# A change to a kernel

A Trainium2 kernel in raw Bass. Each change is traced through the code before it is run; then its result is given, and at the end why.

## The inputs

The reference program's inputs, by name, type and shape:

~~~text
x: float32 [3327, 512]
adj: int32 [3327, 3327]
L0_gnn_w_self: float32 [512, 512]
L0_gnn_w_neigh: float32 [512, 512]
L1_gnn_W: float32 [512, 512]
L1_gnn_a: float32 [256, 1]
L2_gnn_W_lin: float32 [512, 512]
L2_gnn_attn_w: float32 [128]
L3_gnn_W_self: float32 [512, 512]
L3_gnn_b_self: float32 [512]
L3_gnn_W_nb: float32 [512, 512]
L3_gnn_b_nb: float32 [512]
L3_gnn_W_comb: float32 [1024, 512]
L3_gnn_b_comb: float32 [512]
~~~

## The kernel

This version passes the check below. Parts that the changes do not touch are left out, as marked.

~~~python
import concourse.bass as bass
from concourse import mybir
from contextlib import ExitStack
P = 128
N, D = 3327, 512
T = (N + P - 1) // P
NP = T * P
TAIL = N - (T - 1) * P
SPLIT = 120
K = D // P
HALF = NP // 2
CT = 4
CW = CT * P
NCH = (T + CT - 1) // CT
CH = [(0, 7), (7, 6), (13, 7), (20, 6)]
SLOPE = 0.2
# ... lines 17 to 22 stand in the diff
ACT = mybir.ActivationFunctionType
AX = mybir.AxisListType
class Chain:
    def __init__(self, eng, sem, per_step=0, step=0):
        self.eng, self.sem, self.at, self.per, self.n = eng, sem, step * per_step, per_step, 0
    def __call__(self, ins):
        self.n += 1
        ins.then_inc(self.sem, 1)
        self.eng.wait_ge(self.sem, self.at + self.n)
    def done(self):
        assert self.n == self.per, (self.n, self.per)
def warm(t):
    return not isinstance(t, int) or t >= 2
def in_pairs(eng, n, body):
    body(0, 0)
    body(1, 1)
    last = n - 2 + n % 2 if n % 2 == 0 else n - 1
    with eng.Fori(2, last - 1, 2) as t:
        body(t, 0)
        body(t + 1, 1)
    for t in range(last, n):
        body(t, t % 2)
def in_fours(eng, n, body):
    assert n % 4 == 2
    body(0, 0)
    body(1, 1)
    with eng.Fori(2, n - 4, 4) as s:
        for i in range(4):
            body(s + i, (2 + i) % 4)
    for s in range(n - 4, n):
        body(s, s % 4)
def skewed(eng, body):
    for j in range(-2, 2):
        body(j, j % 2)
    with eng.Fori(2, T - 5, 2) as j:
# ... lines 58 to 63 left out
def weights_block(nc, w, scr, ident, ones):
    with ExitStack() as ctx:
        def sb(name, shape, dt=F32):
            return ctx.enter_context(nc.sbuf_tensor("w_" + name, shape, dt))
        def sem(name):
            return ctx.enter_context(nc.semaphore("w_" + name))
# ... lines 70 to 74 left out
        fold = [sb(f"fold{i}", [P, K, D]) for i in range(2)]
# ... lines 76 to 78 left out
        bias = sb("bias", [P, D])
# ... lines 80 to 82 left out
        ps = [ctx.enter_context(nc.psum_tensor(f"w_ps{i}", [P, D], F32)) for i in range(2)]
        loaded, consts, matrix_done, bank_read, chain = (
            sem("loaded"), sem("consts"), sem("matrix_done"), sem("bank_read"), sem("chain"))
# ... lines 86 to 89 left out
        block = ctx.enter_context(nc.Block())
        @block.sync
        def _(sp):
# ... lines 93 to 100 left out
            with nc.allow_non_contiguous_dma("two bias vectors laid over partitions"):
                sp.dma_start(bcol[:, 0, :], w["L3_gnn_b_self"].rearrange("(k p) -> p k", p=P)).then_inc(loaded, 16)
                sp.dma_start(bcol[:, 1, :], w["L3_gnn_b_nb"].rearrange("(k p) -> p k", p=P)).then_inc(loaded, 16)
                for t0 in range(0, NP, NP // 2):
                    n = min(NP // 2, N - t0)
                    sp.dma_start(scr["x0"][t0:t0 + n], w["x"][t0:t0 + n, 0:1].rearrange("a b -> (a b)")).then_inc(stored, 16)
            sp.wait_ge(bank_read, 2 * K)
            sp.dma_start(scr["w0t"], trans[names[0]][:]).then_inc(stored, 16)
            sp.dma_start(scr["w2t"], trans[names[1]][:]).then_inc(stored, 16)
            sp.wait_ge(bank_read, 4 * K + 2 * K + 2)
            sp.dma_start(scr["fold"][0], fold[0][:]).then_inc(stored, 16)
            sp.dma_start(scr["fold"][1], fold[1][:]).then_inc(stored, 16)
            sp.dma_start(scr["bias"], bias[:]).then_inc(stored, 16)
            sp.dma_start(scr["nrow"], nrow[:]).then_inc(stored, 16)
            sp.wait_ge(stored, 8 * 16)
        @block.gpsimd
        def _(pool):
            pc = Chain(pool, pool_chain)
            pc(nc.gpsimd.memset(ident[:], 0.0))
            pc(nc.gpsimd.affine_select(out=ident[:], in_=ident[:], compare_op=ALU.not_equal, fill=1.0,
                                       base=0, pattern=[[-1, P]], channel_multiplier=1))
            nc.gpsimd.memset(ones[:], 1.0).then_inc(consts, 1)
        @block.tensor
        def _(pe):
            pe.wait_ge(consts, 1)
            m = 0
            for i, n in enumerate(names):
                pe.wait_ge(mat_in[i], 16)
                for k in range(K):
                    if m >= 2:
                        pe.wait_ge(bank_read, m - 1)
                    for o in range(K):
                        last = nc.tensor.transpose(ps[m % 2][:, o * P:(o + 1) * P],
# ... lines 134 to 138 left out
            for i, n in enumerate(names[2:]):
                for f in range(K):
                    pe.wait_ge(bank_read, m - 1)
                    for c in range(K):
                        last = nc.tensor.matmul(ps[m % 2][:], trans[n][:, c, f * P:(f + 1) * P],
# ... lines 144 to 157 left out
        def _(dve):
            link = Chain(dve, chain)
            m = 0
            for n in names:
                for k in range(K):
                    dve.wait_ge(matrix_done, m + 1)
                    nc.vector.tensor_copy(trans[n][:, k, :], ps[m % 2][:]).then_inc(bank_read, 1)
# ... lines 165 to 174 left out
            for i in range(2):
                for f in range(K):
                    dve.wait_ge(matrix_done, m + 1)
                    nc.vector.tensor_copy(fold[i][:, f, :], ps[m % 2][:]).then_inc(bank_read, 1)
                    m += 1
            dve.wait_ge(matrix_done, m + 1)
            nc.vector.tensor_tensor(bias[:], ps[m % 2][:], bcomb[:], ALU.add).then_inc(bank_read, 1)
            m += 1
            dve.wait_ge(matrix_done, m + 1)
            nc.vector.tensor_copy(nrow[:], ps[m % 2][:]).then_inc(bank_read, 1)
def layer0_block(nc, x, adj, w, scr, ident, adjT, h, scores, degree, hmean, ones):
    H, d = 4, 128
    with ExitStack() as ctx:
        def sb(name, shape, dt=F32):
            return ctx.enter_context(nc.sbuf_tensor("l0_" + name, shape, dt))
        def pb(name, shape, dt=F32):
            return ctx.enter_context(nc.psum_tensor("l0_" + name, shape, dt))
        def sem(name):
            return ctx.enter_context(nc.semaphore("l0_" + name))
# ... lines 194 to 201 left out
        xin = [sb(f"xin{i}", [P, D]) for i in range(2)]
        xT = sb("xT", [P, K, P])
# ... lines 204 to 210 left out
        st = sb("st", [P, 6])
        spacer = sb("spacer", [P, 1])
        mv = sb("mv", [P, 2])
        ve = sb("ve", [P, 1])
        sd = sb("sd", [P, 1])
        rstd = sb("rstd", [P, 1])
        tp = [pb(f"tp{i}", [P, 1024], BF16) for i in range(2)]
        p_x, p_y, p_x1, p_h = pb("px", [P, D]), pb("py", [P, D]), pb("px1", [P, D]), pb("ph", [P, D])
        prod = pb("prod", [P, 2 * D])
        consts_in, x0_in, sum_done, prod_ready, score_done = (
            sem("consts_in"), sem("x0_in"), sem("sum_done"), sem("prod_ready"), sem("score_done"))
        pads_zero, last_pad = sem("pads_zero"), sem("last_pad")
        rows_in = [sem(f"rows_in{i}") for i in range(2)]
        x_in = [sem(f"x_in{i}") for i in range(2)]
        ident_ready, chain = sem("ident_ready"), sem("chain")
        conv_done, tp_done, cols_ready = sem("conv_done"), sem("tp_done"), sem("cols_ready")
        px_done, xT_ready, y_done = sem("px_done"), sem("xT_ready"), sem("y_done")
        s_ready, y_read, res_done, var_ready, std_ready, x1_ready = (
            sem("s_ready"), sem("y_read"), sem("res_done"), sem("var_ready"), sem("std_ready"), sem("x1_ready"))
# ... lines 230 to 232 left out
        hsum_done, hmean_done, rstd_ready = sem("hsum_done"), sem("hmean_done"), sem("rstd_ready")
        adj_t = adj[0:(T - 1) * P, :].rearrange("(t p) c -> t p c", p=P)
        x_t = x[0:(T - 1) * P, :].rearrange("(t p) c -> t p c", p=P)
        x1_t = scr["x1"].rearrange("(t p) c -> t p c", p=P)
        tail = (T - 1) * P
        block = ctx.enter_context(nc.Block())
        @block.sync
        def _(sp):
            for dst, src in ((w0, scr["w0t"]), (w1, w["L1_gnn_W"].rearrange("(k p) c -> p k c", p=P)),
                             (avec, w["L1_gnn_a"].rearrange("a b -> (a b)").partition_broadcast(P)),
                             (nrow, scr["nrow"])):
                sp.dma_start(dst[:], src).then_inc(consts_in, 16)
            sp.dma_start(x0row[:, 0:N], scr["x0"][0:N].partition_broadcast(P)).then_inc(x0_in, 16)
            def body(t, b):
                edge = isinstance(t, int) and t == T - 1
                for hf in range(2):
# ... lines 249 to 252 left out
                    if edge:
                        sp.wait_ge(last_pad, hf + 1)
                        for lo, hi in ((0, SPLIT), (SPLIT, TAIL)):
                            sp.dma_start(rows[hf][lo:hi, 0:width],
                                         adj[tail + lo:tail + hi, at]).then_inc(rows_in[hf], 16)
# ... lines 258 to 261 left out
            def features(t, b):
                if warm(t):
                    sp.wait_ge(res_done, t - 1)
                if isinstance(t, int) and t == T - 1:
                    sp.wait_ge(last_pad, 3)
                    for lo, hi in ((0, SPLIT), (SPLIT, TAIL)):
                        sp.dma_start(xin[b][lo:hi, :], x[tail + lo:tail + hi, :]).then_inc(x_in[b], 16)
                else:
                    sp.dma_start(xin[b][:], x_t[t]).then_inc(x_in[b], 16)
# ... lines 271 to 273 left out
        def _(pool):
# ... lines 275 to 285 left out
            def body(t, b):
                if not (isinstance(t, int) and t == 0):
                    late(t - 1, 1 - b)
# ... lines 289 to 293 left out
        def _(pe):
            pe.wait_ge(consts_in, 64)
            pe.wait_ge(ident_ready, 1)
            def columns(t, hf):
                pe.wait_ge(conv_done, 2 * t + hf + 1)
                for c in (2 * hf, 2 * hf + 1):
                    if c >= 2 or not (isinstance(t, int) and t == 0):
                        pe.wait_ge(cols_ready, 4 * t + c - 1)
# ... lines 302 to 306 left out
            def transpose0(t, b):
                pe.wait_ge(x_in[b], 8 * (t - b) + 16 + (16 if isinstance(t, int) and t == T - 1 else 0))
                if not (isinstance(t, int) and t == 0):
                    pe.wait_ge(xT_ready, t)
                for k in range(K):
                    last = nc.tensor.transpose(p_x[:, k * P:(k + 1) * P], xin[b][:, k * P:(k + 1) * P], ident[:])
                last.then_inc(px_done, 1)
            def project0(t):
                pe.wait_ge(xT_ready, t + 1)
# ... lines 316 to 334 left out
            def body(j, b):
                if exists(j + 1):
                    columns(j + 1, 0)
                if exists(j - 1):
                    transpose1(j - 1, 1 - b)
                if exists(j):
                    project0(j)
                if exists(j + 1):
                    columns(j + 1, 1)
                    transpose0(j + 1, 1 - b)
                if exists(j - 1):
                    project1(j - 1)
            skewed(pe, body)
            pe.wait_ge(hsum_done, T + 1)
            nc.tensor.matmul(p_y[:], ones[:], hsum[:], start=True, stop=True).then_inc(hmean_done, 1)
        @block.scalar
        def _(act):
            def convert(t, b, hf):
                edge = 16 if isinstance(t, int) and t == T - 1 else 0
                act.wait_ge(rows_in[hf], 16 * t + 16 + edge)
                if not (isinstance(t, int) and t == 0):
                    act.wait_ge(tp_done, 4 * (t - 1) + 2 * (hf + 1))
                elif hf == 0:
                    act.wait_ge(pads_zero, 1)
                if hf == 0 and warm(t):
                    act.wait_ge(s_ready, 2 * (t - 1))
                nc.scalar.activation(rows_bf[hf][:], rows[hf][:], ACT.Copy,
                                     accum_out=deg2[b][:, hf:hf + 1]).then_inc(conv_done, 1)
            def release(t, hf):
                act.wait_ge(conv_done, 2 * t + hf + 1)
                act.sem_inc(rows_free[hf], 1)
            def columns(t, hf):
                for c in (2 * hf, 2 * hf + 1):
                    act.wait_ge(tp_done, 4 * t + c + 1)
                    j0, n = CH[c]
                    nc.scalar.copy(adjT[:, j0:j0 + n, bass.ds(t * P, P)],
                                   tp[c % 2][:, 0:n * P].rearrange("p (n c) -> p n c", c=P)).then_inc(cols_ready, 1)
            def turned0(t):
                act.wait_ge(px_done, t + 1)
                if not (isinstance(t, int) and t == 0):
                    act.wait_ge(y_done, t)
                nc.scalar.copy(xT[:].rearrange("p k c -> p (k c)"), p_x[:]).then_inc(xT_ready, 1)
# ... lines 377 to 381 left out
            def root(t):
                act.wait_ge(var_ready, t + 1)
                nc.scalar.activation(sd[:], ve[:], ACT.Sqrt).then_inc(std_ready, 1)
# ... lines 385 to 410 left out
        def _(dve):
            nc.vector.tensor_copy(identb[:], ident[:]).then_inc(ident_ready, 1)
            def sums(t, hf):
# ... lines 414 to 450 left out
            def norm(t, b):
                first = isinstance(t, int) and t == 0
                link = Chain(dve, chain, 2, t)
                res = x1[b]
# ... lines 455 to 471 left out
            def scale(t, b):
                res = x1[b]
# ... lines 474 to 478 left out
            def body(j, b):
                if exists(j + 2):
                    sums(j + 2, 0)
                if exists(j - 2):
                    head_scores(j - 2)
                if exists(j + 2):
                    sums(j + 2, 1)
                if exists(j):
                    norm(j, b)
                if exists(j + 2):
                    degrees(j + 2, b)
                if exists(j):
                    scale(j, b)
                if isinstance(j, int) and j == T - 3:
                    nc.vector.memset(xin[1][96:P, :], 0.0).then_inc(last_pad, 1)
            skewed(dve, body)
            head_scores(T - 1)
class Attention:
    def __init__(self, nc, ctx, tag, H, x_old, x_new, rho_rows, ident, h, scores, extra, mean):
        self.nc, self.ctx, self.tag, self.H, self.d = nc, ctx, tag, H, D // H
# ... lines 499 to 502 left out
        self.parts = [(i, min(P, H * T - i)) for i in range(0, H * T, P)]
        sb, sem = self.sb, self.sem
        self.Bj, self.qj, self.rho = sb("Bj", [P, T, H]), sb("qj", [P, T, H]), sb("rho", [P, H, T])
        self.smax, self.smax_all = sb("smax", [P, H]), sb("smax_all", [P, H])
        self.rden = sb("rden", [P, CT, H])
        self.xin = [sb(f"xin{i}", [P, D]) for i in range(2)]
        self.z, self.rl = sb("z", [P, D]), sb("rl", [P, D])
        self.e = sb("e", [P, D]) if mean is not None else None
        self.mone, self.mhalf, self.epsc = sb("mone", [P, 1]), sb("mhalf", [P, 1]), sb("epsc", [P, 1])
        self.sm, self.nm, self.ss, self.var, self.rstd, self.shift = (
            sb(n, [P, 1]) for n in ("sm", "nm", "ss", "var", "rstd", "shift"))
# ... lines 514 to 517 left out
        self.x_in = [sem(f"x_in{i}") for i in range(2)]
# ... lines 519 to 522 left out
                             "var_ready", "rstd_ready", "tile_done", "act_chain"))
    def sb(self, name, shape, dt=F32):
        return self.ctx.enter_context(self.nc.sbuf_tensor(self.tag + name, shape, dt))
    def sem(self, name):
        return self.ctx.enter_context(self.nc.semaphore(self.tag + name))
    def vector_factors(self, dve):
        nc, H, scores = self.nc, self.H, self.scores
        link = Chain(dve, self.chain)
# ... lines 531 to 614 left out
    def scalar_tile(self, act, c, i):
# ... lines 616 to 618 left out
        link = Chain(act, self.act_chain, 4, n)
        if not (isinstance(n, int) and n < 2):
            act.wait_ge(self.x_out[b], 8 * (n - b))
        act.dma_start(x[:], self.x_in_t[n]).then_inc(self.x_in[b], 16)
        if self.mean is not None:
            act.wait_ge(self.z_ready, 2 * n + 2)
# ... lines 625 to 627 left out
            nc.scalar.activation(e[:], e[:], ACT.Relu, scale=-1.0, bias=1.0).then_inc(self.elu_ready, 1)
# ... lines 629 to 632 left out
        nc.scalar.activation(self.var[:], self.ss[:], ACT.Identity, bias=self.epsc[:],
                             scale=1.0 / D).then_inc(self.var_ready, 1)
        act.wait_ge(self.rstd_ready, n + 1)
        link(nc.scalar.activation(self.shift[:], self.nm[:], ACT.Identity, scale=self.rstd[:]))
        nc.scalar.activation(x[:], x[:], ACT.Identity, bias=self.shift[:], scale=self.rstd[:]).then_inc(self.tile_done, 1)
# ... lines 638 to 643 left out
def chunk_tiles(c):
    return T - CT * (NCH - 1) if isinstance(c, int) and c == NCH - 1 else CT
def attention1_block(nc, scr, ident, adjT, h, scores, empty, hmean):
# ... lines 647 to 649 left out
    with ExitStack() as ctx:
        A = Attention(nc, ctx, "a1_", H, scr["x1"], scr["x2"], scr["rho"], ident, h, scores, empty, hmean)
# ... lines 652 to 654 left out
        acc = [[ctx.enter_context(nc.psum_tensor(f"a1_acc{s}_{k}", [P, D], F32)) for k in range(2)]
# ... lines 656 to 659 left out
        block = ctx.enter_context(nc.Block())
        @block.sync
        def _(sp):
            A.sync_rho(sp)
            def chunk(c, cb):
                w = chunk_tiles(c)
                for head in range(H):
                    if not (isinstance(c, int) and c == 0 and head < 2):
                        sp.wait_ge(w_ready, T * (H * c + head - 1))
                    sp.dma_start(rho_b[head % 2][:, 0:w * P],
                                 scr["rho"][bass.ds(head * T + CT * c, w), :].rearrange("a b -> (a b)")
                                 .partition_broadcast(P)).then_inc(rho_in[head % 2], 16)
            for c in range(NCH):
                chunk(c, c % 2)
        @block.vector
        def _(dve):
            dve.sem_inc(w_free, W)
            A.vector_factors(dve)
            A.vector_rho(dve, p_rho)
            def chunk(c, cb):
                w = chunk_tiles(c) * P
                for head in range(H):
                    dve.wait_ge(rho_in[head % 2], 32 * c + 16 * (head // 2) + 16)
                    def step(j, b):
                        b = (b + T * head) % W
                        n = T * (H * c + head) + j
                        dve.wait_ge(w_free, n + 1)
                        nc.vector.scalar_tensor_tensor(
                            out=wgt[b][:, 0:w], in0=rho_b[head % 2][:, 0:w],
                            scalar=A.qj[:, bass.ds(j, 1), head],
                            in1=adjT[:, bass.ds(j, 1), bass.ds(CW * c, w)].rearrange("p a c -> p (a c)"),
                            op0=ALU.max, op1=ALU.mult).then_inc(w_ready, 1)
# ... lines 692 to 694 left out
        def _(pe):
            A.tensor_rho(pe, p_rho)
            def chunk(c, cb):
                w = chunk_tiles(c)
                for head in range(H):
                    bank = acc[head % 2]
                    def step(j, b):
# ... lines 702 to 704 left out
                        first, end = isinstance(j, int) and j == 0, isinstance(j, int) and j == T - 1
# ... lines 706 to 720 left out
        def _(pool):
            A.pool_scale(pool)
            def chunk(c, cb):
                pool.wait_ge(att_ready, H * c + H)
                A.pool_denominators(pool, att[cb], c)
                for i in range(chunk_tiles(c)):
                    A.pool_tile(pool, att[cb], c, i)
            in_pairs(pool, NCH, chunk)
        @block.scalar
        def _(act):
# ... lines 731 to 747 left out
def attention2_block(nc, scr, ident, adjT, h, scores, padrow):
    H, d = 8, 64
    Q = 4
    with ExitStack() as ctx:
        A = Attention(nc, ctx, "a2_", H, scr["x2"], scr["x3"], scr["rho"], ident, h, scores, padrow, None)
# ... lines 753 to 755 left out
        sums = A.sb("sums", [P, 3, CW])
        acc = [[ctx.enter_context(nc.psum_tensor(f"a2_acc{s}_{k}", [P, CW], F32)) for k in range(3)]
# ... lines 758 to 762 left out
        block = ctx.enter_context(nc.Block())
        @block.sync
        def _(sp):
            A.sync_rho(sp)
            by_head = scr["rho"].rearrange("(h t) p -> h (t p)", h=H)
            def chunk(c, cb):
                w = chunk_tiles(c) * P
                for q in range(2):
                    if not (isinstance(c, int) and c == 0):
                        sp.wait_ge(w_ready, 2 * T * (2 * c + q - 1))
                    sp.dma_start(rho_b[q][:, :, 0:w],
                                 by_head[q * Q:(q + 1) * Q, bass.ds(CW * c, w)].partition_broadcast(P)
                                 ).then_inc(rho_in[q], 16)
            for c in range(NCH):
                chunk(c, c % 2)
        @block.vector
        def _(dve):
            A.vector_factors(dve)
            A.vector_rho(dve, back[0])
            def chunk(c, cb):
                w = chunk_tiles(c) * P
                for q in range(2):
                    dve.wait_ge(rho_in[q], 16 * c + 16)
                    def step(j, b):
                        n = T * (2 * c + q) + j
                        if not (isinstance(n, int) and n < 2):
                            dve.wait_ge(w_used, n - 1)
                        for k in range(Q):
                            last = nc.vector.scalar_tensor_tensor(
                                out=wgt[b][:, k, 0:w], in0=rho_b[q][:, k, 0:w],
                                scalar=A.qj[:, bass.ds(j, 1), q * Q + k],
                                in1=adjT[:, bass.ds(j, 1), bass.ds(CW * c, w)].rearrange("p a c -> p (a c)"),
                                op0=ALU.max, op1=ALU.mult)
                            if k % 2 == 1:
                                last.then_inc(w_ready, 1)
# ... lines 798 to 800 left out
        def _(pe):
# ... lines 802 to 850 left out
            pe.wait_ge(sums_ready, 2 * NCH)
            for i in range(chunk_tiles(NCH - 1)):
                transposes(NCH - 1, 1, i)
        @block.gpsimd
        def _(pool):
            A.pool_scale(pool)
            def chunk(c, cb):
                pool.wait_ge(att_ready, 2 * CT * c + 2 * chunk_tiles(c))
                A.pool_denominators(pool, att, c)
                for i in range(chunk_tiles(c)):
                    A.pool_tile(pool, att, c, i)
            in_pairs(pool, NCH, chunk)
        @block.scalar
        def _(act):
            A.scalar_exps(act)
            def copy_out(c, q):
                w = chunk_tiles(c)
                act.wait_ge(w_used, T * (2 * c + q + 1))
                if not (isinstance(c, int) and c == 0 and q == 0):
                    act.wait_ge(back_done, 2 * CT * c + w * q)
                for k in range(3):
                    last = nc.scalar.copy(sums[:, k, 0:w * P], acc[q][k][:, 0:w * P])
                last.then_inc(sums_ready, 1)
                if q == 0 and not (isinstance(c, int) and c == 0):
                    act.wait_ge(A.r_ready, CT * c)
                for i in range(w):
                    act.wait_ge(back_done, 2 * CT * c + w * q + i + 1)
                    nc.scalar.copy(att[:, i, q * Q:(q + 1) * Q, 0:d],
                                   back[i % 2][:, 0:2 * P].rearrange("p (h d) -> p h d", d=d))
                    nc.scalar.copy(att[:, i, q * Q:(q + 1) * Q, d],
                                   back[i % 2][:, 2 * P:3 * P].rearrange("p (h d) -> p h d", d=32)[:, :, 0]
                                   ).then_inc(att_ready, 1)
            def chunk(c, cb):
                copy_out(c, 0)
                copy_out(c, 1)
                for i in range(chunk_tiles(c)):
                    A.scalar_tile(act, c, i)
            in_pairs(act, NCH, chunk)
            A.stored(act)
def project2_block(nc, scr, attn_w, ident, h, scores):
    H, d = 8, 64
    with ExitStack() as ctx:
        def sb(name, shape, dt=F32):
            return ctx.enter_context(nc.sbuf_tensor("p2_" + name, shape, dt))
        def pb(name):
            return ctx.enter_context(nc.psum_tensor("p2_" + name, [P, D], F32))
        def sem(name):
            return ctx.enter_context(nc.semaphore("p2_" + name))
# ... lines 899 to 901 left out
        xin = [sb(f"xin{i}", [P, D]) for i in range(2)]
        xT = [sb(f"xT{i}", [P, K, P]) for i in range(2)]
        p_x, p_h = ([pb(f"{n}{i}") for i in range(2)] for n in ("px", "ph"))
        consts_in, px_done, xT_ready, h_done, h_ready, prod_ready, score_done = (
            sem("consts_in"), sem("px_done"), sem("xT_ready"), sem("h_done"), sem("h_ready"),
            sem("prod_ready"), sem("score_done"))
        x_in = [sem(f"x_in{i}") for i in range(2)]
        x_t = scr["x2"].rearrange("(t p) c -> t p c", p=P)
        block = ctx.enter_context(nc.Block())
        @block.sync
        def _(sp):
            sp.dma_start(w2[:], scr["w2t"]).then_inc(consts_in, 16)
            sp.dma_start(avec[:], attn_w.partition_broadcast(P)).then_inc(consts_in, 16)
            def body(t, b):
                if warm(t):
                    sp.wait_ge(px_done, t - 1)
                sp.dma_start(xin[b][:], x_t[t]).then_inc(x_in[b], 16)
            in_pairs(sp, T, body)
        @block.gpsimd
        def _(pool):
            nc.gpsimd.memset(h[:, :, :, d:d + 1], 1.0)
        @block.tensor
        def _(pe):
            pe.wait_ge(consts_in, 32)
            def transposes(t, b):
                pe.wait_ge(x_in[b], 8 * (t - b) + 16)
                if warm(t):
                    pe.wait_ge(xT_ready, t - 1)
                for k in range(K):
                    last = nc.tensor.transpose(p_x[b][:, k * P:(k + 1) * P], xin[b][:, k * P:(k + 1) * P], ident[:])
                last.then_inc(px_done, 1)
            def project(t, b):
                pe.wait_ge(xT_ready, t + 1)
                if not (isinstance(t, int) and t < 2):
                    pe.wait_ge(h_ready, t - 1)
                for k in range(K):
                    last = nc.tensor.matmul(p_h[b][:], xT[b][:, k, :], w2[:, k, :], start=(k == 0), stop=(k == K - 1))
                last.then_inc(h_done, 1)
            def body(t, b):
                transposes(t, b)
                if not (isinstance(t, int) and t == 0):
                    project(t - 1, 1 - b)
            in_pairs(pe, T, body)
            project(T - 1, 1)
        @block.vector
        def _(dve):
            def body(t, b):
                dve.wait_ge(px_done, t + 1)
                if warm(t):
                    dve.wait_ge(h_done, t - 1)
                nc.vector.tensor_copy(xT[b][:].rearrange("p k c -> p (k c)"), p_x[b][:]).then_inc(xT_ready, 1)
                if warm(t):
                    head_scores(t - 2)
            def head_scores(t):
                dve.wait_ge(h_ready, t + 1)
                for k in range(2):
                    nc.vector.tensor_tensor(prod[:, k * D:(k + 1) * D].rearrange("p (h d) -> p h d", d=d),
                                            h[:, t, :, 0:d],
                                            avec[:, k * d:(k + 1) * d].unsqueeze(1).to_broadcast([P, H, d]),
                                            ALU.mult).then_inc(prod_ready, 1)
                dve.wait_ge(prod_ready, 2 * t + 2)
                nc.vector.reduce_sum(scores[:, t, 0:2 * H], prod[:].rearrange("p (h d) -> p h d", d=d),
                                     AX.X).then_inc(score_done, 1)
                dve.wait_ge(score_done, t + 1)
            dve.wait_ge(consts_in, 32)
            in_pairs(dve, T, body)
            head_scores(T - 2)
            head_scores(T - 1)
        @block.scalar
        def _(act):
            def body(t, b):
                act.wait_ge(h_done, t + 1)
                nc.scalar.copy(h[:, t, :, 0:d], p_h[b][:].rearrange("p (h d) -> p h d", d=d)).then_inc(h_ready, 1)
# ... lines 975 to 1027 stand in the diff
                        pe.wait_ge(xT_ready, t - 1)
# ... lines 1029 to 1091 stand in the diff
        tail = (T - 1) * P
# ... lines 1093 to 1112 stand in the diff
            sp.wait_ge(o_out[0], 16 * (T // 2))
# ... lines 1114 to 1174 stand in the diff
        return nc.dram_tensor(name, shape, F32, kind="Internal").ap()
# ... lines 1176 to 1182 stand in the diff
        ident = sb("ident", [P, P])
        ones = sb("ones", [P, P])
        weights_block(nc, w, scr, ident, ones)
        degree = sb("degree", [P, T])
        padrow = sb("padrow", [P, T])
        empty = sb("empty", [P, T])
        adjT = sb("adjT", [P, T, NP], U8)
        with ExitStack() as c2:
            hbuf = c2.enter_context(nc.sbuf_tensor("hbuf", [P, T * (D + 8)], F32))
            scores = c2.enter_context(nc.sbuf_tensor("scores", [P, T, 16], F32))
            h1 = hbuf[:, 0:T * (D + 4)].rearrange("p (t h d) -> p t h d", t=T, h=4)
            h2 = hbuf[:].rearrange("p (t h d) -> p t h d", t=T, h=8)
            hmean = c2.enter_context(nc.sbuf_tensor("hmean", [P, D], F32))
            layer0_block(nc, x, adj, w, scr, ident, adjT, h1, scores, degree, hmean, ones)
            pad_block(nc, padrow, empty, degree, ident)
            attention1_block(nc, scr, ident, adjT, h1, scores, empty, hmean)
            project2_block(nc, scr, w["L2_gnn_attn_w"], ident, h2, scores)
            attention2_block(nc, scr, ident, adjT, h2, scores, padrow)
        layer3_block(nc, out, scr, ident, adjT, degree)
def pad_block(nc, padrow, empty, degree, ident):
    with ExitStack() as ctx:
        zeroed = ctx.enter_context(nc.semaphore("pad_zeroed"))
        block = ctx.enter_context(nc.Block())
        @block.vector
        def _(dve):
            nc.vector.tensor_scalar(empty[:], degree[:], 0.0, None, ALU.is_equal)
            nc.vector.memset(padrow[:], 0.0).then_inc(zeroed, 1)
            dve.wait_ge(zeroed, 1)
            nc.vector.tensor_copy(padrow[:, T - 1:T], ident[:, P - 1:P])
_INS = ['x', 'adj', 'L0_gnn_w_self', 'L0_gnn_w_neigh', 'L1_gnn_W', 'L1_gnn_a', 'L2_gnn_W_lin', 'L2_gnn_attn_w',
        'L3_gnn_W_self', 'L3_gnn_b_self', 'L3_gnn_W_nb', 'L3_gnn_b_nb', 'L3_gnn_W_comb', 'L3_gnn_b_comb']
def kernel(**inputs):
# ... lines 1215 to 1220 left out
    for name in _INS:
        a = _np.ascontiguousarray(inputs[name])
        arrays[f"in_{name}_dram"] = a
        aps[name] = nc.dram_tensor(f"in_{name}_dram", a.shape, _mybir.dt.from_np(a.dtype), kind="ExternalInput").ap()
# ... lines 1225 to 1228 left out
~~~

## The check

Each version is built for the chip and then run in the instruction-level simulator with its race detector on. The run must end, and the outputs must be finite and agree with the reference within bounds. A version can fail by a data race, a semaphore race, a deadlock, NaN or inf, wrong values, a read of memory that it has not written, or a refusal by the build. The simulator fills memory that was never written with NaN and refuses most reads of bytes that still belong to an earlier tile.

## Change 1, to the kernel above

~~~diff
--- before.py
+++ after.py
@@ -17,6 +17,7 @@
 EPS = 1e-5
 F32 = mybir.dt.float32
 BF16 = mybir.dt.bfloat16
+F32R = mybir.dt.float32r
 I32 = mybir.dt.int32
 U8 = mybir.dt.uint8
 ALU = mybir.AluOpType
@@ -975,53 +976,61 @@
             in_pairs(act, T, body)
 def layer3_block(nc, out, scr, ident, adjT, degree):
     with ExitStack() as ctx:
-        def sb(name, shape, dt=F32):
-            return ctx.enter_context(nc.sbuf_tensor("l3_" + name, shape, dt))
-        def pb(name, ctx=ctx):
-            return ctx.enter_context(nc.psum_tensor("l3_" + name, [P, D], F32))
         def sem(name):
             return ctx.enter_context(nc.semaphore("l3_" + name))
-        parts = sb("parts", [P, T, 3, D], BF16)
         x_t = scr["x3"].rearrange("(t p) c -> t p c", p=P)
         z_t = scr["z"].rearrange("(t p) c -> t p c", p=P)
-        with ExitStack() as c2:
-            def sb2(name, shape, dt=F32):
-                return c2.enter_context(nc.sbuf_tensor("l3_" + name, shape, dt))
-            wf = [sb2(f"wf{i}", [P, K, D]) for i in range(2)]
-            bias = sb2("bias", [P, D])
-            xin = [sb2(f"xin{i}", [P, D]) for i in range(2)]
-            xT = [sb2(f"xT{i}", [P, K, P]) for i in range(2)]
-            zt = [sb2(f"zt{i}", [P, D]) for i in range(2)]
-            r1, r2 = sb2("r1", [P, D]), sb2("r2", [P, D])
-            p_x, p_z, p_y = ([pb(f"{n}{i}", c2) for i in range(2)] for n in ("px", "pz", "py"))
-            consts_in, px_done, xT_ready, zy_done, z_ready, y_ready, r1_ready, mid_ready, r2_ready = (
-                sem("consts_in"), sem("px_done"), sem("xT_ready"), sem("zy_done"), sem("z_ready"),
-                sem("y_ready"), sem("r1_ready"), sem("mid_ready"), sem("r2_ready"))
-            hi_ready = sem("hi_ready")
-            x_in = [sem(f"x_in{i}") for i in range(2)]
-            z_out = [sem(f"z_out{i}") for i in range(2)]
-            block = c2.enter_context(nc.Block())
+        consts_in, w_nb_in, px_done, xT_ready, zmm_done, z_ready, ymm_done, hi_ready, lo_ready = (
+            sem("consts_in"), sem("w_nb_in"), sem("px_done"), sem("xT_ready"), sem("zmm_done"),
+            sem("z_ready"), sem("ymm_done"), sem("hi_ready"), sem("lo_ready"))
+        x_in, z_out, xT_out, xT_in = ([sem(f"{n}{i}") for i in range(2)]
+                                      for n in ("x_in", "z_out", "xT_out", "xT_in"))
+        c2 = ExitStack()
+        w_nb = c2.enter_context(nc.sbuf_tensor("l3_w_nb", [P, K, D], F32, side="right"))
+        xT2 = [c2.enter_context(nc.sbuf_tensor(f"l3_xT2_{i}", [P, K, P], F32, side="right")) for i in range(2)]
+        with ExitStack() as c1:
+            def sb1(name, shape):
+                return c1.enter_context(nc.sbuf_tensor("l3_" + name, shape, F32))
+            def pb1(name):
+                return [c1.enter_context(nc.psum_tensor(f"l3_{name}{i}", [P, D], F32)) for i in range(2)]
+            xin, zt = [sb1(f"xin{i}", [P, D]) for i in range(2)], [sb1(f"zt{i}", [P, D]) for i in range(2)]
+            xT = [sb1(f"xT{i}", [P, K, P]) for i in range(2)]
+            bias, w_self = sb1("bias", [P, D]), sb1("w_self", [P, K, D])
+            p_x, p_z = pb1("px"), pb1("pz")
+            block = c1.enter_context(nc.Block())
             @block.sync
             def _(sp):
-                for i in range(2):
-                    sp.dma_start(wf[i][:], scr["fold"][i]).then_inc(consts_in, 16)
+                sp.dma_start(w_self[:], scr["fold"][0]).then_inc(consts_in, 16)
                 sp.dma_start(bias[:], scr["bias"]).then_inc(consts_in, 16)
-                def body(t, b):
+                def load_x(t, b):
                     if warm(t):
                         sp.wait_ge(px_done, t - 1)
                     sp.dma_start(xin[b][:], x_t[t]).then_inc(x_in[b], 16)
-                in_pairs(sp, T, body)
+                    if isinstance(t, int) and t == 1:
+                        sp.dma_start(w_nb[:], scr["fold"][1]).then_inc(w_nb_in, 16)
+                    if warm(t):
+                        store_xT(t - 2, b)
+                def store_xT(t, b):
+                    sp.wait_ge(xT_ready, t + 1)
+                    sp.dma_start(scr["x3T"][t], xT[b][:]).then_inc(xT_out[b], 16)
+                in_pairs(sp, T, load_x)
+                store_xT(T - 2, 0)
+                store_xT(T - 1, 1)
+                for t in range(2):
+                    sp.wait_ge(xT_out[t], 16)
+                    sp.dma_start(xT2[t][:], scr["x3T"][t]).then_inc(xT_in[t], 16)
             @block.gpsimd
             def _(pool):
-                def body(t, b):
+                def store(t, b):
                     pool.wait_ge(z_ready, t + 1)
                     pool.dma_start(z_t[t], zt[b][:]).then_inc(z_out[b], 16)
-                in_pairs(pool, T, body)
+                in_pairs(pool, T, store)
                 for b in range(2):
                     pool.wait_ge(z_out[b], 16 * (T // 2))
+                    pool.wait_ge(xT_out[b], 16 * (T // 2))
             @block.tensor
             def _(pe):
-                pe.wait_ge(consts_in, 48)
+                pe.wait_ge(consts_in, 32)
                 def transposes(t, b):
                     pe.wait_ge(x_in[b], 8 * (t - b) + 16)
                     if warm(t):
@@ -1029,63 +1038,89 @@
                     for k in range(K):
                         last = nc.tensor.transpose(p_x[b][:, k * P:(k + 1) * P], xin[b][:, k * P:(k + 1) * P], ident[:])
                     last.then_inc(px_done, 1)
-                def project(t, b):
+                def project_z(t, b):
                     pe.wait_ge(xT_ready, t + 1)
                     if not (isinstance(t, int) and t < 2):
                         pe.wait_ge(z_ready, t - 1)
-                        pe.wait_ge(r1_ready, t - 1)
-                    for ps, wm in ((p_z[b], wf[0]), (p_y[b], wf[1])):
-                        for k in range(K):
-                            last = nc.tensor.matmul(ps[:], xT[b][:, k, :], wm[:, k, :], start=(k == 0), stop=(k == K - 1))
-                    last.then_inc(zy_done, 1)
+                    for k in range(K):
+                        last = nc.tensor.matmul(p_z[b][:], xT[b][:, k, :], w_self[:, k, :],
+                                                start=(k == 0), stop=(k == K - 1))
+                    last.then_inc(zmm_done, 1)
                 def body(t, b):
                     transposes(t, b)
                     if not (isinstance(t, int) and t == 0):
-                        project(t - 1, 1 - b)
+                        project_z(t - 1, 1 - b)
                 in_pairs(pe, T, body)
-                project(T - 1, 1)
+                project_z(T - 1, 1)
             @block.scalar
             def _(act):
-                def body(t, b):
+                def turned(t, b):
                     act.wait_ge(px_done, t + 1)
                     if warm(t):
-                        act.wait_ge(zy_done, t - 1)
+                        act.wait_ge(zmm_done, t - 1)
+                        act.wait_ge(xT_out[b], 8 * (t - b))
                     nc.scalar.copy(xT[b][:].rearrange("p k c -> p (k c)"), p_x[b][:]).then_inc(xT_ready, 1)
-                    if not (isinstance(t, int) and t == 0):
-                        high(t - 1, 1 - b)
-                def high(t, b):
-                    act.wait_ge(zy_done, t + 1)
-                    nc.scalar.copy(parts[:, t, 0, :], p_y[b][:]).then_inc(hi_ready, 1)
-                in_pairs(act, T, body)
-                high(T - 1, 1)
+                in_pairs(act, T, turned)
             @block.vector
             def _(dve):
-                dve.wait_ge(consts_in, 48)
-                def body(t, b):
-                    dve.wait_ge(hi_ready, t + 1)
+                dve.wait_ge(consts_in, 32)
+                def add_bias(t, b):
+                    dve.wait_ge(zmm_done, t + 1)
                     if warm(t):
                         dve.wait_ge(z_out[b], 8 * (t - b))
                     nc.vector.tensor_tensor(zt[b][:], p_z[b][:], bias[:], ALU.add).then_inc(z_ready, 1)
-                    nc.vector.tensor_tensor(r1[:], p_y[b][:], parts[:, t, 0, :], ALU.subtract).then_inc(r1_ready, 1)
-                    dve.wait_ge(r1_ready, t + 1)
-                    nc.vector.tensor_copy(parts[:, t, 1, :], r1[:]).then_inc(mid_ready, 1)
-                    dve.wait_ge(mid_ready, t + 1)
-                    nc.vector.tensor_tensor(r2[:], r1[:], parts[:, t, 1, :], ALU.subtract).then_inc(r2_ready, 1)
-                    dve.wait_ge(r2_ready, t + 1)
-                    nc.vector.tensor_copy(parts[:, t, 2, :], r2[:])
-                in_pairs(dve, T, body)
-        cols = [sb(f"cols{i}", [P, T, P], BF16) for i in range(2)]
+                in_pairs(dve, T, add_bias)
+        parts = ctx.enter_context(nc.sbuf_tensor("l3_parts", [P, T, 2, D], F32R))
+        with c2:
+            p_y = [c2.enter_context(nc.psum_tensor(f"l3_py{i}", [P, D], F32)) for i in range(2)]
+            block = c2.enter_context(nc.Block())
+            @block.sync
+            def _(sp):
+                with sp.Fori(2, T - 1, 2) as t:
+                    for b in range(2):
+                        sp.wait_ge(ymm_done, t + b - 1)
+                        sp.dma_start(xT2[b][:], scr["x3T"][t + b]).then_inc(xT_in[b], 16)
+            @block.tensor
+            def _(pe):
+                def project_y(t, b):
+                    if isinstance(t, int) and t == 0:
+                        pe.wait_ge(w_nb_in, 16)
+                    pe.wait_ge(xT_in[b], 8 * (t - b) + 16)
+                    if warm(t):
+                        pe.wait_ge(lo_ready, t - 1)
+                    for k in range(K):
+                        last = nc.tensor.matmul(p_y[b][:], xT2[b][:, k, :], w_nb[:, k, :],
+                                                start=(k == 0), stop=(k == K - 1))
+                    last.then_inc(ymm_done, 1)
+                in_pairs(pe, T, project_y)
+            @block.scalar
+            def _(act):
+                def high(t, b):
+                    act.wait_ge(ymm_done, t + 1)
+                    nc.scalar.copy(parts[:, t, 0, :], p_y[b][:]).then_inc(hi_ready, 1)
+                in_pairs(act, T, high)
+            @block.vector
+            def _(dve):
+                def low(t, b):
+                    dve.wait_ge(hi_ready, t + 1)
+                    nc.vector.tensor_tensor(parts[:, t, 1, :], p_y[b][:], parts[:, t, 0, :].bitcast(F32),
+                                            ALU.subtract).then_inc(lo_ready, 1)
+                in_pairs(dve, T, low)
+        def sb(name, shape, dt=F32):
+            return ctx.enter_context(nc.sbuf_tensor("l3_" + name, shape, dt))
+        C = 4
+        cols = [sb(f"cols{i}", [P, CW], F32R) for i in range(C)]
         xin = [sb(f"xres{i}", [P, D]) for i in range(2)]
         zin = [sb(f"zres{i}", [P, D]) for i in range(2)]
-        res = sb("res", [P, D])
-        o = [sb(f"o{i}", [P, D]) for i in range(2)]
         rdeg = sb("rdeg", [P, T])
-        st, mv, ve, sd, rstd = sb("st", [P, 6]), sb("mv", [P, 2]), sb("ve", [P, 1]), sb("sd", [P, 1]), sb("rstd", [P, 1])
+        mhalf = sb("mhalf", [P, 1])
+        st, mv, ve, rstd = sb("st", [P, 6]), sb("mv", [P, 2]), sb("ve", [P, 1]), sb("rstd", [P, 1])
         spacer = sb("spacer", [P, 1])
-        acc = [pb(f"acc{i}") for i in range(2)]
-        cols_ready, sum_done, chain, acc_read, var_ready, std_ready, o_ready, xz_used, chain0, res_ready = (
-            sem("cols_ready"), sem("sum_done"), sem("chain"), sem("acc_read"), sem("var_ready"),
-            sem("std_ready"), sem("o_ready"), sem("xz_used"), sem("chain0"), sem("res_ready"))
+        acc = [[ctx.enter_context(nc.psum_tensor(f"l3_acc{s}_{i}", [P, D], F32)) for i in range(CT)]
+               for s in range(2)]
+        cols_ready, cols_free, sum_done, chain, acc_read, var_ready, rstd_ready, o_ready, chain0, res_ready = (
+            sem("cols_ready"), sem("cols_free"), sem("sum_done"), sem("chain"), sem("acc_read"),
+            sem("var_ready"), sem("rstd_ready"), sem("o_ready"), sem("chain0"), sem("res_ready"))
         in_ = [sem(f"in{i}") for i in range(2)]
         o_out = [sem(f"o_out{i}") for i in range(2)]
         out_t = out[0:(T - 1) * P, :].rearrange("(t p) c -> t p c", p=P)
@@ -1093,20 +1128,22 @@
         block = ctx.enter_context(nc.Block())
         @block.sync
         def _(sp):
+            def load(t, b):
+                if warm(t):
+                    sp.wait_ge(o_out[b], 8 * (t - b))
+                sp.dma_start(xin[b][:], x_t[t]).then_inc(in_[b], 16)
+                sp.dma_start(zin[b][:], z_t[t]).then_inc(in_[b], 16)
             def store(t, b):
                 sp.wait_ge(o_ready, t + 1)
                 if isinstance(t, int) and t == T - 1:
                     for lo, hi in ((0, SPLIT), (SPLIT, TAIL)):
-                        sp.dma_start(out[tail + lo:tail + hi, :], o[b][lo:hi, :]).then_inc(o_out[b], 16)
+                        sp.dma_start(out[tail + lo:tail + hi, :], zin[b][lo:hi, :]).then_inc(o_out[b], 16)
                 else:
-                    sp.dma_start(out_t[t], o[b][:]).then_inc(o_out[b], 16)
+                    sp.dma_start(out_t[t], zin[b][:]).then_inc(o_out[b], 16)
             def body(t, b):
                 if warm(t):
-                    sp.wait_ge(res_ready, t - 1)
-                sp.dma_start(xin[b][:], x_t[t]).then_inc(in_[b], 16)
-                sp.dma_start(zin[b][:], z_t[t]).then_inc(in_[b], 16)
-                if warm(t):
                     store(t - 2, b)
+                load(t, b)
             in_pairs(sp, T, body)
             store(T - 2, 0)
             store(T - 1, 1)
@@ -1114,61 +1151,71 @@
             sp.wait_ge(o_out[1], 16 * (T // 2) + 16)
         @block.scalar
         def _(act):
-            def convert(t, b):
-                if warm(t):
-                    act.wait_ge(sum_done, t - 1)
-                nc.scalar.copy(cols[b][:], adjT[:, :, bass.ds(t * P, P)]).then_inc(cols_ready, 1)
-            def root(t):
-                act.wait_ge(var_ready, t + 1)
-                nc.scalar.activation(sd[:], ve[:], ACT.Sqrt).then_inc(std_ready, 1)
-            def body(t, b):
-                convert(t, b)
-                if warm(t):
-                    root(t - 2)
-            in_pairs(act, T, body)
-            root(T - 2)
-            root(T - 1)
+            act.sem_inc(cols_free, C)
+            def group(g, gb):
+                w = chunk_tiles(g) * P
+                def convert(j, b):
+                    b = (b + T * gb) % C
+                    act.wait_ge(cols_free, T * g + j + 1)
+                    nc.scalar.copy(cols[b][:, 0:w],
+                                   adjT[:, bass.ds(j, 1), bass.ds(CW * g, w)].rearrange("p a c -> p (a c)")
+                                   ).then_inc(cols_ready, 1)
+                in_fours(act, T, convert)
+            in_pairs(act, NCH, group)
         @block.tensor
         def _(pe):
-            def body(t, b):
-                pe.wait_ge(cols_ready, t + 1)
-                if warm(t):
-                    pe.wait_ge(acc_read, t - 1)
-                for j in range(T):
-                    for p in range(3):
-                        last = nc.tensor.matmul(acc[b][:], cols[b][:, j, :], parts[:, j, p, :],
-                                                start=(j == 0 and p == 0), stop=(j == T - 1 and p == 2))
-                last.then_inc(sum_done, 1)
-            in_pairs(pe, T, body)
+            def group(g, gb):
+                def step(j, b):
+                    b = (b + T * gb) % C
+                    first, end = isinstance(j, int) and j == 0, isinstance(j, int) and j == T - 1
+                    if first and warm(g):
+                        pe.wait_ge(acc_read, CT * (g - 1))
+                    pe.wait_ge(cols_ready, T * g + j + 1)
+                    for i in range(chunk_tiles(g)):
+                        for k in range(2):
+                            last = nc.tensor.matmul(acc[gb][i][:], cols[b][:, i * P:(i + 1) * P],
+                                                    parts[:, bass.ds(j, 1), k, :].rearrange("p a c -> p (a c)"),
+                                                    start=first and k == 0, stop=end and k == 1)
+                    last.then_inc(cols_free, 1)
+                in_fours(pe, T, step)
+                pe.wait_ge(cols_free, T * g + T + C)
+                pe.sem_inc(sum_done, 1)
+            in_pairs(pe, NCH, group)
+        @block.gpsimd
+        def _(pool):
+            nc.gpsimd.memset(mhalf[:], -0.5)
+            def root(t, b):
+                pool.wait_ge(var_ready, t + 1)
+                nc.gpsimd.tensor_tensor(rstd[:], ve[:], mhalf[:], ALU.pow).then_inc(rstd_ready, 1)
+            in_pairs(pool, T, root)
         @block.vector
         def _(dve):
             link0 = Chain(dve, chain0)
             link0(nc.vector.tensor_scalar(rdeg[:], degree[:], 1.0, None, ALU.max))
             link0(nc.vector.reciprocal(rdeg[:], rdeg[:]))
-            def body(t, b):
-                link = Chain(dve, chain, 3, t)
-                dve.wait_ge(sum_done, t + 1)
+            def group(g, gb):
+                dve.wait_ge(sum_done, g + 1)
+                for i in range(chunk_tiles(g)):
+                    tile(CT * g + i, i % 2, acc[gb][i])
+            def tile(t, b, sums):
+                link = Chain(dve, chain, 2, t)
                 dve.wait_ge(in_[b], 16 * (t - b) + 32)
-                if not (isinstance(t, int) and t == 0):
-                    dve.wait_ge(o_ready, t)
-                nc.vector.scalar_tensor_tensor(out=res[:], in0=acc[b][:], scalar=rdeg[:, bass.ds(t, 1)], in1=zin[b][:],
+                nc.vector.scalar_tensor_tensor(out=zin[b][:], in0=sums[:], scalar=rdeg[:, bass.ds(t, 1)], in1=zin[b][:],
                                                op0=ALU.mult, op1=ALU.add).then_inc(acc_read, 1)
                 dve.wait_ge(acc_read, t + 1)
-                nc.vector.scalar_tensor_tensor(out=res[:], in0=res[:], scalar=0.0, in1=xin[b][:],
+                nc.vector.scalar_tensor_tensor(out=xin[b][:], in0=zin[b][:], scalar=0.0, in1=xin[b][:],
                                                op0=ALU.max, op1=ALU.add).then_inc(res_ready, 1)
                 dve.wait_ge(res_ready, t + 1)
-                link(nc.vector.bn_stats(st[:], res[:]))
+                link(nc.vector.bn_stats(st[:], xin[b][:]))
                 nc.vector.memset(spacer[:], 0.0)
                 link(nc.vector.bn_aggr(mv[:], st[:]))
                 nc.vector.tensor_scalar(ve[:], mv[:, 1:2], EPS, None, ALU.add).then_inc(var_ready, 1)
-                dve.wait_ge(std_ready, t + 1)
-                link(nc.vector.reciprocal(rstd[:], sd[:]))
-                if warm(t):
-                    dve.wait_ge(o_out[b], 8 * (t - b))
-                nc.vector.tensor_scalar(o[b][:], res[:], mv[:, 0:1], rstd[:], ALU.subtract,
+                dve.wait_ge(rstd_ready, t + 1)
+                nc.vector.tensor_scalar(zin[b][:], xin[b][:], mv[:, 0:1], rstd[:], ALU.subtract,
                                         ALU.mult).then_inc(o_ready, 1)
+                dve.wait_ge(o_ready, t + 1)
                 link.done()
-            in_pairs(dve, T, body)
+            in_pairs(dve, NCH, group)
 def build(nc, w, out):
     x, adj = w["x"], w["adj"]
     def dram(name, shape):
@@ -1176,7 +1223,8 @@
     scr = {"w0t": dram("w0t", [P, K, D]), "w2t": dram("w2t", [P, K, D]), "fold": dram("fold", [2, P, K, D]),
            "x0": dram("x0_row", [NP]), "bias": dram("bias_all", [P, D]),
            "nrow": dram("nrow", [P, D]), "x1": dram("x1", [NP, D]), "x2": dram("x2", [NP, D]),
-           "x3": dram("x3", [NP, D]), "z": dram("z", [NP, D]), "rho": dram("rho", [8 * T, P])}
+           "x3": dram("x3", [NP, D]), "z": dram("z", [NP, D]), "x3T": dram("x3T", [T, P, K, P]),
+           "rho": dram("rho", [8 * T, P])}
     with ExitStack() as ctx:
         def sb(name, shape, dt=F32):
             return ctx.enter_context(nc.sbuf_tensor(name, shape, dt))
~~~

### Trace

1. The diff, hunk by hunk.
 - `F32R` is added.
 - Layer 3 phase 1: `w_self`, `bias`, `xin`, `zt`, `xT`, banks `px`/`pz`. It writes `scr["z"]` and the new `scr["x3T"]`, and loads `w_nb` and `xT2` on the right side.
 - Layer 3 phase 2: `xT2` and `w_nb` go through `p_y` into `parts` [P,26,2,512] F32R.
 - Phase 3 setup: four `cols` slots, eight `acc` banks, `mhalf`, and the semaphores `cols_free` and `rstd_ready`. `res`, `o` and `sd` go.
 - Phase 3 sync: stores leave from `zin`, and `load` follows `store`.
 - Phase 3 engines: ACT converts by group, PE accumulates by group, GpSimd computes `rstd`, and DVE runs tile by tile.
 - `build` adds `x3T`.

2. Constants: T = 26, NP = 3328, TAIL = 127, NCH = 7, `chunk_tiles(6)` = 26 - 24 = 2. `in_pairs` over 26 gives 0, 1, the loop 2..22 in pairs (to 23), then 24, 25. Over 7 it gives 0, 1, loop starts 2 and 4, then (6,0). `in_fours(26)` asserts 26 % 4 == 2, loops from 2, 6, 10, 14, 18, then 22..25.

3. Space in bytes per partition. Persistent: adjT 26*3328 = 86528, ident and ones 1024, three [P,26] tensors 312, sum 87864. `parts` is 26*2*512*4 = 106496, giving 194360. Phase 2 adds 8192 + 4096 on the right: 206648. Phase 3 adds cols 8192, xin 4096, zin 4096, rdeg 104 and six small tensors of 48: 210896. Padding each tensor to 32 bytes gives 211136. The Trainium skill's SBUF page leaves about 208 KiB, so it fits with about 1,700 bytes. PSUM: 2*4 banks of 512 fp32 is exactly eight, and `c1` and `c2` have released theirs.

4. Phase 1, can `xT[b]` be overwritten while it is stored? `turned(2,0)` waits `zmm_done` >= 1 and `xT_out[0]` >= 8*2 = 16. `store_xT(0)` waits `xT_ready` >= 1 and is issued inside `load_x(2)`. `turned(24,0)` waits 192, the twelve stores 0..22. Only one store per semaphore is in flight, because store 2 needs `xT_ready` >= 3, which needs `xT_out[0]` >= 16. Closed by `act.wait_ge(xT_out[b], 8 * (t - b))`.

5. Phase 1 deadlock? SP at t = 2 needs `px_done` >= 1 and `xT_ready` >= 1, both from tile 0. At t = 4 it needs `px_done` >= 3, and transposes(2) needs the load already issued. It moves. `consts_in` receives 16 + 16 = 32, the awaited value. `p_z[b]` is reused after `z_ready` >= t-1, and `zt[b]` after `z_out[b]` >= 8*(t-b).

6. Do transfers cross the phases safely? SP reads `x3T[0]` and `x3T[1]` after `xT_out` >= 16, the first store. GpSimd waits `xT_out[b]` and `z_out[b]` >= 16*13 = 208 before its block ends, so all of `x3T` and `z` has landed. The xT2 and w_nb loads may still fly, but they sit on the right side, away from `parts`; phase 2 waits `w_nb_in` >= 16 and `xT_in[b]` >= 8*(t-b)+16.

7. Phase 2. SP for t+b = 2 waits `ymm_done` >= 1 and fills xT2[0]; the last trip fills tiles 24 and 25. PE at t = 2 waits xT_in[0] >= 32 and `lo_ready` >= 1. ACT reads `p_y[b]`, and DVE reads the same bank only after `hi_ready` >= t+1. No bank collision; `lo_ready` guards reuse. The `.bitcast(F32)` keeps 4 bytes. The low part is the remainder of the written high part, and adjacency 0/1 is exact, so two parts keep ample precision. Both operands of the later matmul are F32R and are written in that dtype. The Trainium skill gives no further float32r operand rule.

8. Phase 3 slots. Global step n = 26g + j, slot (j%4 + 26*gb)%4. For g = 1, j = 0 the slot is 2 and n = 26, 26%4 = 2. ACT waits `cols_free` >= n+1; with 4 initial credits this means steps up to n-4 are finished. After group g PE waits 26g+30 = 4+26(g+1), exact. The initial `sem_inc` precedes ACT's first wait and therefore every PE increment. Last group: columns 3072..3327, w = 256, in bounds.

9. Accumulation. `start` only at j = 0, k = 0, `end` only at j = 25, k = 1, both Python integers, one bank per tile. Group 2 waits `acc_read` >= 4 and group 6 waits 20: all tiles of the group two back have been read. `sum_done` comes after a wait on matmul completions, so it is not an early sequencer signal.

10. DVE tile. t = 4g+i, b = i%2 = t%2. `in_[b]` at t = 2 needs 64, two pairs of loads. `Chain(dve, chain, 2, t)` has two links, bn_stats and bn_aggr, so `done()` holds. In-place `zin` and `xin` steps are separated by waits on `acc_read`, `res_ready` and `o_ready`. SP reloads after `o_out[b]` >= 8*(t-b), with the store issued first. Final counts are 208 and 224, matching thirteen stores and one extra tail piece.

11. GpSimd root, variable by variable. `ve` is written with `var_ready` and read after `var_ready` >= t+1. `rstd` is overwritten only after the next `var_ready`, which follows `o_ready` >= t+1. ve = variance + 1e-5 is positive, so power -0.5 is finite. GpSimd touches no PSUM.

12. Who writes `mhalf` before its first read? `nc.gpsimd.memset(mhalf[:], -0.5)` carries no `then_inc`. The next engine instruction is `nc.gpsimd.tensor_tensor(rstd[:], ve[:], mhalf[:], ALU.pow)`, behind only `pool.wait_ge(var_ready, t + 1)`. Does `var_ready` imply the memset completed? At t = 0 its producer is DVE, whose own waits back are `chain0`, `sum_done`, `in_[0]`, `acc_read`, `res_ready`, `chain`: none contains a GpSimd increment. `rstd_ready` comes after the read. So the write and first read have only issue order between them.

13. Does issue order suffice? The GPSIMD page of the Trainium skill says completion gates whatever waits on an instruction's semaphore and does not hold back the next Pool instruction. Its measured stale case is a read of partitions of another core; here each core reads its own, so real values are probably -0.5. For a race detector there is still no completion edge. The printed code waits on this pattern elsewhere: `pc(nc.gpsimd.memset(ident[:], 0.0))` before the `affine_select`, and `zeroed` between `memset(padrow)` and the copy. How attention orders its own `mhalf` is in lines left out. The suspicion stays open toward a race.

14. Weighing. Space, counts, banks, slots and phase hand-overs close. The one unclosed access is the read of `mhalf` after an unsignalled memset. That edge is missing on every schedule, so a detector that demands same-engine completion would report it at the first root. A detector that accepts in-order execution on one core's own partitions would let the kernel through. The forecast is a data race on `mhalf`, with a real chance of passing.

Verdict before the run: it fails with a data race (chance of passing: 42 in 100).

### Result

The version failed with a data race.

~~~text
RaceCondition: Single-core race (core 0)
READ(l3_mhalf) without proper synchronization with prior op WRITE(l3_mhalf) which is Pool instruction #413, but this READ is only synchronized with Pool instructions through #412.
Prior Instruction I-13411 :  PL Memset out=[dt.float32@l3_mhalf_set:[[1, 128], [1, 1]]] mode=Const constant=3204448256 
Current Instruction I-13413 :  PL TensorTensor wait:S[l3_var_ready]>=1 out=[dt.float32@l3_rstd_set:[[1, 128], [1, 1]]] in=[dt.float32@l3_ve_set:[[1, 128], [1, 1]], dt.float32@l3_mhalf_set:[[1, 128], [1, 1]]] op=AluOpType.pow  update:S[l3_rstd_ready]++1
~~~

## Trying a fix

Step 12 found it. The message's WRITE, Pool instruction #413 (I-13411), is the unsignalled `nc.gpsimd.memset(mhalf[:], -0.5)`; its READ is I-13413, the first `ALU.pow`, ordered only through #412. `S[l3_var_ready]>=1` carries no Pool completion, so the memset needs its own counted increment and wait.

~~~diff
--- before.py
+++ after.py
@@ -1122,4 +1122,5 @@
             sem("cols_ready"), sem("cols_free"), sem("sum_done"), sem("chain"), sem("acc_read"),
             sem("var_ready"), sem("rstd_ready"), sem("o_ready"), sem("chain0"), sem("res_ready"))
+        mhalf_ready = sem("mhalf_ready")
         in_ = [sem(f"in{i}") for i in range(2)]
         o_out = [sem(f"o_out{i}") for i in range(2)]
@@ -1184,5 +1185,6 @@
         @block.gpsimd
         def _(pool):
-            nc.gpsimd.memset(mhalf[:], -0.5)
+            nc.gpsimd.memset(mhalf[:], -0.5).then_inc(mhalf_ready, 1)
+            pool.wait_ge(mhalf_ready, 1)
             def root(t, b):
                 pool.wait_ge(var_ready, t + 1)
~~~

The wait for `mhalf_ready` >= 1 orders the memset before every `root`, and the memset waits for nothing, so no cycle arises. `mhalf` is never written again. One semaphore is added and no SBUF. The remaining risk is a fault in phase 3 that this early stop hid, such as wrong values from the two float32r parts or a later race; the recounted credits, `ve`, `rstd` and `zin` waits close, so passing is likely. Chance of passing: 87 in 100.

The patched version passed the check.

The run confirms that the added edge was the only order the check missed, and no second fault showed behind it; the patched version was not run on a chip. The patch cures the fault. It gives up no overlap, since the memset is the first Pool instruction of the block and nothing follows it there but the roots, which must wait for `var_ready` anyway. No other printed line of the change needs the same repair.

## Why change 1 failed

The rule that decides the case is the race detector's: program order on Pool does not count as completion of an earlier write, so a later Pool read needs a wait that covers the writer's own increment or one that follows its completion, or a Pool drain between the two. Before the change, layer 3 took the root on ACT with `ACT.Sqrt`, between `var_ready` and `std_ready`, and no Pool instruction there read a tile that Pool had filled.

On a chip, harm is unlikely. Both instructions cover the same 128 partitions of `mhalf`, so each Q7 core reads what it wrote itself. The GPSIMD page of the Trainium skill warns of partitions that a different core wrote, and says a core starts the next instruction after finishing its share. The first root also waits for a whole accumulated group. Chip behaviour is not run.

The trace in hindsight. Step 12 decided it: it traced `var_ready` back and found no GpSimd increment that could cover the memset. The byte totals of step 3 (210896, and 211136 padded) recount as written.

Step 13 left open whether the checker accepts issue order on Pool. The message settles that it does not, even for a core's own partitions. The step's remark about attention's `mhalf` rested on left-out lines, and it said so.

The patched version differs only by the added semaphore, increment and wait, and the check found no fault in the space, slots, banks or phase hand-overs that the trace counted. Step 7's expectation for the F32R operands and the two-part precision holds in the simulator: the build took them and the outputs stayed within bounds.

To carry over. When a GpSimd instruction reads a tile that an earlier GpSimd instruction wrote, check for a wait on the writer's own increment or on one that follows its completion, or for a GpSimd drain between the two. A wait on another engine's semaphore helps only if that engine's chain includes the writer's completion.
